# A change to a kernel

A Trainium2 kernel in raw Bass. Each change is traced through the code before it is run; then its result is given, and at the end why.

## The inputs

From the reference program:

~~~python
kernel_name = 'mk_gnn_ffn_d1_gnn_r8_933d51'
~~~

The reference program's inputs, by name, type and shape:

~~~text
x: float32 [1250, 512]
src: int32 [20000]
dst: int32 [20000]
L0_gnn_W_self: float32 [512, 512]
L0_gnn_W_neigh: float32 [512, 512]
L0_gnn_b: float32 [512]
L0_ffn_w_gate: float32 [1408, 512]
L0_ffn_w_up: float32 [1408, 512]
L0_ffn_w_down: float32 [512, 1408]
~~~

## The kernel

This version passes the check below. Parts that the changes do not touch are left out, as marked.

~~~python
from contextlib import ExitStack
import concourse.bass as bass
from concourse import mybir
F32 = mybir.dt.float32
F32R = mybir.dt.float32r
BF16 = mybir.dt.bfloat16
U16 = mybir.dt.uint16
I32 = mybir.dt.int32
# ... lines 9 to 15 stand in the diff
Q_EPS = 1e-5
SLOPE = 0.01
def gnn_ffn(nc, x, src, dst, w_self, w_neigh, bias, w_gate, w_up, w_down, out):
    N, D = x.shape
    E = src.shape[0]
    F = w_gate.shape[0]
    TP = 125
    NT = N // TP
    KD = D // P
    NF = F // P
# ... lines 26 to 40 stand in the diff
    CW = 512
    base = 17408
# ... lines 43 to 49 stand in the diff
        base += -(-size // 32) * 32
    assert base <= 229368, base
    used = {"small": 0}
    def place(name, shape, dt, region, offset=0):
        return nc.alloc_sbuf_tensor_at(name, shape, dt, offset=at[region] + offset)
    def small(name, shape, dt):
        width = {F32: 4, F32R: 4, I32: 4, BF16: 2, U16: 2}[dt]
        for n in shape[1:]:
            width *= n
        o = used["small"]
        used["small"] = o + -(-width // 32) * 32
        assert used["small"] <= 13184, 0
        return place(name, shape, dt, "small", o)
    x_sb = place("x_sb", [TP, NT, D], F32, "x")
    tq_gu = place("tq_gu", [P, 2 * NF, D], BF16, "tq_gu")
    tq_d = place("tq_d", [P, KD, F], BF16, "tq_d")
    xnT = place("xnT", [P, NT, D], F32, "xz")
# ... lines 67 to 79 stand in the diff
    e_i = place("e_i", [P, 4, P], I32, "a")
    e_f = place("e_f", [P, 4, P], F32, "a", 4 * P * 4)
    x1_hi = place("x1_hi", [P, NT, KD, TQ], F32R, "w")
    x1_lo = place("x1_lo", [P, NT, KD * P], F32R, "xz")
    h_slots = 4
    h_hi = place("h_hi", [P, h_slots, CW], F32R, "y")
    h_lo = place("h_lo", [P, h_slots, CW], F32R, "y", h_slots * CW * 4)
    g_acc = place("g_acc", [P, 2, CW], F32, "y", 8 * CW * 4)
    u_acc = place("u_acc", [P, 2, CW], F32, "y", 10 * CW * 4)
    sg = place("sg", [P, 2, CW], F32, "y", 12 * CW * 4)
    hh = place("hh", [P, 2, CW], F32, "y", 14 * CW * 4)
# ... lines 91 to 95 left out
    assert 16 * CW * 4 <= at["a"] - at["y"] and NT * KD * TQ * 4 <= at["y"] - at["w"]
    ident = small("ident", [P, P], F32)
    ident_b = small("ident_b", [P, P], BF16)
    ones = small("ones", [P, P], F32)
    ones_r = small("ones_r", [P, 2], F32R)
    eps = small("eps", [P, 1], F32)
    iota = small("iota", [P, 512], U16)
    win0 = small("win0", [P, NCP], F32)
    dst_f = small("dst_f", [P, NCP], F32)
    src_hi = small("src_hi", [P, NCP], F32)
# ... lines 106 to 112 stand in the diff
    nscale = small("nscale", [P, 132], F32)
    thr = small("thr", [P, 132], F32)
    bn = small("bn", [P, NT, 6], F32)
    mv = small("mv", [P, NT, 2], F32)
    sd = small("sd", [P, NT], F32)
    rs = small("rs", [P, NT], F32)
    rdeg = small("rdeg", [P, NT], F32)
    ss = small("ss", [P, NT], F32)
    nrm = small("nrm", [P, NT], F32)
    inv = small("inv", [P, NT], F32)
# ... lines 123 to 131 left out
    with ExitStack() as ctx:
        bank = [ctx.enter_context(nc.psum_tensor(f"bank{i}", [P, 512], F32)) for i in range(8)]
        def bf(i):
            return bank[i][:, :].bitcast(BF16)
        def sem(name):
            return ctx.enter_context(nc.semaphore(name))
        const_done = sem("const_done")
        edges_in = sem("edges_in")
        LN_GROUPS = [(0, 1), (1, 2), (2, 4), (4, NT)]
        x_in = [sem(f"x_in{a}") for a, _ in LN_GROUPS]
        w_neigh_in = sem("w_neigh_in")
        w_self_in = sem("w_self_in")
        bias_in = sem("bias_in")
        raw_in = [sem(f"raw_in{i}") for i in range(RAWS)]
        out_done = sem("out_done")
        prep = sem("prep")
        edges_T = sem("edges_T")
# ... lines 149 to 157 left out
        yhi_done = sem("yhi_done")
        ylo_done = sem("ylo_done")
        z_out = sem("z_out")
        z_done = sem("z_done")
# ... lines 162 to 167 stand in the diff
        scales = sem("scales")
        nscales = sem("nscales")
        ternary = sem("ternary")
        SLOTS = 8 * NT
        FIRST = 6
        def chunks_in(slot):
# ... lines 174 to 185 stand in the diff
        for w in (w_gate, w_up):
            for f in range(NF):
                loads.append((w[f * P:(f + 1) * P, :], KD))
        down_loads = [(2, 4), (2, 8), (3, 0), (3, 4), (3, 8), (2, 0)] + [(o, f) for o in (0, 1) for f in (0, 4, 8)]
# ... lines 190 to 194 left out
        assert (2 * NF + 4) * P * 2 >= SBS * SB * P * 2
        job_load = [(l, i) for l, (_, n) in enumerate(loads) for i in range(n)]
        JOBS = len(job_load)
# ... lines 198 to 216 left out
        GB, GC = 50, 32
# ... lines 218 to 228 left out
        hsum = sem("hsum")
# ... lines 230 to 242 left out
        xlo_done = sem("xlo_done")
        NL = len(loads) - LOADS1
        def down_jobs(n):
            lo, hi = (LOADS1 + max(0, min(NL, 3 * i // 2)) for i in (n, n + 1))
# ... lines 247 to 323 left out
        def hh_of(u):
            return (hh[:, u % 2, :] if u < NU - 1 else bank[7])[:, 0:width(u)]
        def took_sem(u, what):
            return act_took if by_act(u, what) else dve_took
        def bank_of(u, what):
            return bank[RING[index[u, what] % len(RING)]]
        def nodes_of(u):
            a, b = CT[UNITS[u][1]]
            return slice(a * TQ, b * TQ)
        def job_of(u, what):
            f, k = UNITS[u][0], int(what[1])
# ... lines 335 to 342 stand in the diff
                        cs = bass.ds(q * GC, GC)
                        dve.drain()
                        nc.vector.tensor_scalar(tmp[:, 0:GC], dst_f[:, cs], blk0[:, bass.ds(k, 1)], None, ALU.subtract)
                        dve.drain()
                        nc.vector.tensor_scalar(win0[:, 0:GC], tmp[:, 0:GC], 0.0, None, ALU.is_ge)
                        dve.drain()
                        nc.vector.scalar_tensor_tensor(out=win0[:, 0:GC], in0=tmp[:, 0:GC], scalar=float(GB - 1),
                                                       in1=win0[:, 0:GC], op0=ALU.is_le, op1=ALU.mult)
                        nc.vector.scalar_tensor_tensor(out=key[:, 0:GC], in0=src_hi[:, cs], scalar=float(GB),
                                                       in1=tmp[:, 0:GC], op0=ALU.mult, op1=ALU.add)
# ... lines 353 to 361 left out
                        for j in range(GC):
                            dve.wait_ge(gen_used, 1 + done + j)
                            nc.vector.tensor_scalar(src_gen[:, 0:TP], iota[:, 0:TP], tmp[:, j:j + 1], None, ALU.is_equal)
                            nc.vector.tensor_scalar(hot_gen[:, 0:NT * GB], iota[:, 0:NT * GB], key[:, j:j + 1], None,
                                                    ALU.is_equal).then_inc(gen_hot, 1)
                    dve.wait_ge(gen_used, 1 + (k + 1) * (GQ * GC))
                    for s in range(NT):
                        last = nc.vector.tensor_scalar(a_t[:, s, bass.ds(k * GB, GB)], bank[7][0:TP, s * GB:(s + 1) * GB],
                                                       1.0, None, ALU.mult)
                    last.then_inc(gen_out, 1)
# ... lines 372 to 375 left out
        def degree_row(c):
            a, b = DEG[c]
            n = (b - a) * TP + (b - a) % 2
            for s in range(NT):
                last = nc.tensor.matmul(bank[7][0:2, 0:n], ones_r[0:TP, :], a_t[:, s, a * TP:a * TP + n],
                                        start=s == 0, stop=s == NT - 1)
            return last
        def degree_columns(c):
            a, b = DEG[c]
            for t in range(a, b):
                last = nc.tensor.matmul(bank[7][0:TP, DEG_COL + t:DEG_COL + t + 1], deg_row[0:1, (t - a) * TP:(t - a + 1) * TP],
                                        ones[0:1, 0:1], start=True, stop=True, skip_group_check=True)
            return last
        def general_pe(pe, any_outside):
            with pe.If(any_outside):
                pe.wait_ge(deg_row_out, 2)
                pe.sem_inc(gen_used, 1)
                with pe.Fori(0, GK) as k:
# ... lines 394 to 398 left out
                    with pe.Fori(1, GQ) as q:
                        for j in range(GC):
                            pe.wait_ge(gen_hot, (k * GQ + q) * GC + j + 1)
                            nc.tensor.matmul(bank[7][0:TP, 0:NT * GB], src_gen[:, 0:TP], hot_gen[:, 0:NT * GB],
                                             start=False, stop=False, skip_group_check=True).then_inc(gen_used, 1)
                pe.wait_ge(gen_out, 1 + GK)
                for c in range(2):
                    degree_row(c).then_inc(gen_sum, 1)
                    pe.wait_ge(gen_taken, c + 1)
                    last = degree_columns(c)
                last.then_inc(gen_sum, 1)
        block = ctx.enter_context(nc.Block())
        @block.sync
        def _(sp):
            def load_x(g):
                a, b = LN_GROUPS[g]
                rows = x[a * TP:b * TP, :].rearrange("(t p) d -> p t d", p=TP)
                sp.dma_start(x_sb[0:112, a:b, :], rows[0:112]).then_inc(x_in[g], 16)
                sp.dma_start(x_sb[112:TP, a:b, :], rows[112:TP]).then_inc(x_in[g], 16)
            load_x(0)
            sp.dma_start(w_sb[:, :, 0:D], w_neigh.rearrange("(k p) n -> p k n", p=P)).then_inc(w_neigh_in, 16)
            sp.wait_ge(const_done, 1)
            for i, v in enumerate((src, dst)):
                sp.dma_start(e_i[:, 2 * i, :], v[0:P * P].rearrange("(c e) -> c e", e=P)).then_inc(edges_in, 16)
                n = E // P - P
                sp.dma_start(e_i[0:n, 2 * i + 1, :], v[P * P:(P + n) * P].rearrange("(c e) -> c e", e=P)).then_inc(edges_in, 16)
                sp.dma_start(e_i[n:n + 1, 2 * i + 1, 0:E - (P + n) * P],
                             v[(P + n) * P:E].rearrange("(c e) -> c e", c=1)).then_inc(edges_in, 16)
            load_x(1)
            sp.dma_start(w_sb[:, :, D:2 * D], w_self.rearrange("(k p) n -> p k n", p=P)).then_inc(w_self_in, 16)
            load_x(2)
            load_x(3)
            sp.dma_start(bias_b[:, :], bias.rearrange("(a n) -> a n", a=1).to_broadcast([P, D])).then_inc(bias_in, 16)
            for l, (w, n) in enumerate(loads):
                if l >= RAWS:
                    sp.wait_ge(ternary, load_end[l - RAWS])
                sp.dma_start(raw[:, l % RAWS, 0:n * P], w).then_inc(raw_in[l % RAWS], 16)
            for t, what in pieces:
                if what == "O":
                    if by_act(t, what):
                        sp.wait_ge(d_added, added[t, what])
                    else:
                        sp.wait_ge(dve_took, took[t, what])
                    sp.dma_start(out[t * TP:t * TP + 112, :], x_sb[0:112, t, :]).then_inc(out_done, 16)
                    if out_of[t] != NU - 1:
                        sp.dma_start(out[t * TP + 112:(t + 1) * TP, :], x_sb[112:TP, t, :]).then_inc(out_done, 16)
            sp.wait_ge(out_done, 32 * NT)
        @block.gpsimd
        def _(pool):
            nc.gpsimd.memset(e_i[:], -1).then_inc(const_done, 1)
            nc.gpsimd.memset(ident[:], 1.0).then_inc(const_done, 1)
            nc.gpsimd.memset(ident_b[:], 1.0).then_inc(const_done, 1)
            pool.wait_ge(const_done, 3)
# ... lines 452 to 459 stand in the diff
                           allow_small_or_imprecise_dtypes=True).then_inc(const_done, 1)
# ... lines 461 to 466 stand in the diff
                nc.gpsimd.tensor_scalar(thr[:, js], absum[:, js], 0.5 / P, 0.5 * Q_EPS, ALU.mult, ALU.add).then_inc(scales, 1)
# ... lines 468 to 474 stand in the diff
            for l in range(LOADS1, len(loads)):
                scales_of(l)
            nc.gpsimd.tensor_scalar(nscale[:], absum[:], 1.0 / P, Q_EPS, ALU.mult, ALU.add).then_inc(nscales, 1)
            def add_down(u, what):
# ... lines 479 to 483 left out
                to = acc[:, int(what[1]), nodes_of(u)]
                nc.gpsimd.tensor_tensor(to, to, d_one[:, o, slot, 0:width(u)], ALU.add).then_inc(d_added, 1)
            for n in range(NU + LAG):
                if 1 <= n < NU:
# ... lines 488 to 493 left out
                    nc.gpsimd.tensor_tensor(hh[:, u % 2, 0:w], sg[:, u % 2, 0:w], u_acc[:, u % 2, 0:w], ALU.mult).then_inc(h_done, 1)
                if (n - LAG, "D1") in added:
                    add_down(n - LAG, "D1")
                if 1 <= n < NU:
# ... lines 498 to 502 left out
                    nc.gpsimd.tensor_tensor(h_lo[:, u % h_slots, 0:w], hh[:, u % 2, 0:w], h_hi[:, u % h_slots, 0:w].bitcast(F32),
                                            ALU.subtract).then_inc(hlo_done, 1)
                if (n - LAG, "D3") in added:
                    add_down(n - LAG, "D3")
                for p in added:
                    if p[1] == "O" and turn_of[p] == n:
                        o, slot = stage[p]
                        pool.wait_ge(act_took, took[p])
                        nc.gpsimd.tensor_tensor(x_sb[:, p[0], :], x_sb[:, p[0], :], d_one[0:TP, o, slot, 0:D],
                                                ALU.add).then_inc(d_added, 1)
        @block.scalar
        def _(act):
            def layernorm_root(g, ready, var, sdev, done):
                a, b = g
                act.wait_ge(ready, b)
# ... lines 518 to 524 stand in the diff
            def batches_in(slot):
                cs = chunks_in(slot + 3)
                return [c // SB for c in cs if c % SB == 0]
            def abs_of(j):
                l, i = job_load[j]
                act.wait_ge(raw_in[l % RAWS], 16 * (l // RAWS + 1))
                if i == 0 and l >= MAGS:
                    act.wait_ge(ternary, load_end[l - MAGS])
                if j == JOBS1:
                    act.wait_ge(rdeg_done, 1)
                nc.scalar.activation(mag_of(j), raw_of(j), ACT.Abs, accum_out=absum[:, j:j + 1]).then_inc(abs_done, 1)
            def degree_out(c):
                n = (DEG[c][1] - DEG[c][0]) * TP
                act.wait_ge(deg_rows, c + 1)
                nc.scalar.activation(deg_row[:, 0:n], bank[7][0:2, 0:n], ACT.Copy).then_inc(deg_row_out, 1)
            act.wait_ge(const_done, 11)
# ... lines 541 to 547 stand in the diff
                    nc.scalar.activation(nrm[:, 0:1], eps[:], ACT.Sqrt)
                    layernorm_root(LN_GROUPS[0], stats, mv, sd, root)
                    act.wait_ge(xn_T, 1)
                    nc.scalar.activation(xnT[:, 0, 0:KD * TP], bank[3][:, 0:KD * TP], ACT.Copy).then_inc(xnT_done, 1)
# ... lines 552 to 556 left out
                if i == 6 and t < NT:
                    act.wait_ge(y_ready, t + 1)
                    nc.scalar.activation(y_hi[:, t, :], bank[4 + t % 2][0:TP, :], ACT.Copy).then_inc(yhi_done, 1)
                if i == 2 and 1 <= t <= NT:
                    act.wait_ge(z_ready, t)
                    nc.scalar.activation(z[:, t - 1, :], bank[6][0:TP, :], ACT.Copy).then_inc(z_out, 1)
                if i == 5 and t + 1 < NT:
                    act.wait_ge(xn_T, t + 2)
                    nc.scalar.activation(xnT[:, t + 1, 0:KD * TP], bank[3][:, 0:KD * TP], ACT.Copy).then_inc(xnT_done, 1)
                if slot < SLOTS:
# ... lines 567 to 578 stand in the diff
                act.wait_ge(stats1, t + 1)
                nc.scalar.activation(sd1[0:TP, t:t + 1], mv1[0:TP, t:t + 1, 1], ACT.Sqrt, bias=eps[0:TP, :]).then_inc(root1, 1)
            def normalize1(t):
                act.wait_ge(rstd1, 2 * t + 2)
# ... lines 583 to 586 left out
            def x1_high(t):
                act.wait_ge(x1n_T, t + 1)
                if t == 8:
                    act.wait_ge(ternary, JOBS)
                nc.scalar.activation(x1_hi[:, t, :, :].rearrange("p k s -> p (k s)"), x1_bank(t)[:, 0:KD * TQ],
                                     ACT.Copy).then_inc(xhi_done, 1)
            def ternary_out(f, down):
# ... lines 594 to 599 left out
                else:
                    nc.scalar.activation(t_d[:, t_slot[f], :], bf(7)[:, 0:D], ACT.Sign).then_inc(t_done, 1)
            for n in range(NT):
# ... lines 603 to 608 left out
                nc.scalar.activation(bank[3][0:TP, :], z[:, n, :], ACT.Square, accum_out=ss[0:TP, n:n + 1]).then_inc(squares, 1)
# ... lines 610 to 688 left out
        def _(dve):
            steps = [0]
            def link(ins):
                steps[0] += 1
                ins.then_inc(prep, 1)
                dve.wait_ge(prep, steps[0])
            def normalize(t):
                if t >= 2:
                    dve.wait_ge(xn_T, t - 1)
                nc.vector.tensor_scalar(xn[0:TP, t % 2, :], x_sb[:, t, :], mv[0:TP, t, 0:1], rs[0:TP, t:t + 1],
                                        ALU.subtract, ALU.mult).then_inc(normed, 1)
# ... lines 700 to 711 left out
            def ternary_of(j):
                dve.wait_ge(scales, job_load[j][0] + 1)
                nc.vector.scalar_tensor_tensor(out=tq_of(j), in0=mag_of(j), scalar=thr[:, j:j + 1], in1=raw_of(j),
                                               op0=ALU.is_gt, op1=ALU.mult).then_inc(ternary, 1)
            dve.wait_ge(const_done, 11)
            nc.vector.tensor_copy(ones_r[:], ones[:, 0:2]).then_inc(prep, 1)
            steps[0] += 1
            statistics(LN_GROUPS[0])
            reciprocals(0)
            normalize(0)
            dve.wait_ge(edges_in, 96)
            nc.vector.tensor_copy(e_f[:], e_i[:]).then_inc(prep, 1)
# ... lines 724 to 747 stand in the diff
                    statistics(LN_GROUPS[2])
                if slot == 7:
                    reciprocals(2)
                if slot == 10:
# ... lines 752 to 756 left out
                if i == 2 and 1 <= t <= NT:
                    dve.wait_ge(yhi_done, t)
                    if t - 1 == NT - MAGS:
                        dve.wait_ge(ternary, JOBS1)
                    nc.vector.tensor_tensor(y_lo[:, t - 1, :], bank[4 + (t - 1) % 2][0:TP, :],
                                            y_hi[:, t - 1, :].bitcast(F32), ALU.subtract).then_inc(ylo_done, 1)
                if slot < SLOTS:
                    for c in chunks_in(slot + 1):
                        if c % SB == 0:
                            b, n = c // SB, min(SB, NC - c)
                            dve.wait_ge(src_wide, b + 1)
# ... lines 768 to 776 stand in the diff
            def inverse_degrees(a, b, columns, step):
                dve.wait_ge(deg_ready, columns)
                nc.vector.tensor_scalar(rs[0:TP, a:b], bank[7][0:TP, DEG_COL + a:DEG_COL + b], 1.0, None, ALU.max).then_inc(rdeg_done, 1)
                dve.wait_ge(rdeg_done, step + 1)
                nc.vector.reciprocal(rdeg[0:TP, a:b], rs[0:TP, a:b]).then_inc(rdeg_done, 1)
                dve.wait_ge(rdeg_done, step + 2)
            inverse_degrees(0, DEG[1][1], 2, 0)
            def neighbour_sum(t):
                dve.wait_ge(n_ready, t + 1)
                dve.wait_ge(z_done, t + 1)
                nc.vector.scalar_tensor_tensor(out=z[:, t, :], in0=bank[4 + t % 2][0:TP, :], scalar=rdeg[0:TP, t:t + 1],
                                               in1=z[:, t, :], op0=ALU.mult, op1=ALU.add).then_inc(hsum, 1)
            def leak(t):
                dve.wait_ge(hsum, t + 1)
                nc.vector.scalar_tensor_tensor(out=z[:, t, :], in0=z[:, t, :], scalar=SLOPE, in1=z[:, t, :],
                                               op0=ALU.mult, op1=ALU.max).then_inc(leaky, 1)
            def residual(t, between=None):
# ... lines 794 to 800 left out
                nc.vector.scalar_tensor_tensor(out=x_sb[:, t, :], in0=z[:, t, :], scalar=inv[0:TP, t:t + 1],
                                               in1=x_sb[:, t, :], op0=ALU.mult, op1=ALU.add).then_inc(x1_done, 1)
# ... lines 803 to 833 left out
            def take(u, what):
                w, k, j = width(u), int(what[1]), job_of(u, what)
                to = {"G": g_acc[:, u % 2, 0:w], "U": u_acc[:, u % 2, 0:w], "D": acc[:, k, nodes_of(u)]}[what[0]]
# ... lines 837 to 858 left out
            for n in range(NU + LAG):
                for what in TURN:
# ... lines 861 to 865 left out
                    if n == NU - 1 and what == "U3":
# ... lines 867 to 869 left out
                        nc.vector.tensor_tensor(hh_of(n), sg_of(n), u_acc[:, n % 2, 0:width(n)], ALU.mult).then_inc(h_done, 1)
# ... lines 871 to 878 left out
                for t, what in pieces:
                    if what == "O" and n == turn_of[t, what] and not by_act(t, what):
                        dve.wait_ge(piece_ready, index[t, what] + 1)
                        nc.vector.tensor_tensor(x_sb[:, t, :], bank_of(t, what)[0:TP, :], x_sb[:, t, :],
                                                ALU.add).then_inc(dve_took, 1)
        @block.tensor
        def _(pe):
            def transpose_xn(t, ready, to, done, n=TP):
                pe.wait_ge(ready, t + 1)
                for k in range(KD):
                    last = nc.tensor.transpose(to[:, k * n:(k + 1) * n], xn[0:n, t % 2, k * P:(k + 1) * P], ident[0:n, 0:n])
# ... lines 890 to 908 stand in the diff
                t, i = divmod(slot, 8)
                if i == 0:
                    pe.wait_ge(xnT_done, t + 1)
# ... lines 912 to 919 stand in the diff
                    pe.wait_ge(z_out, t)
                if slot == 4:
                    pe.wait_ge(w_self_in, 16)
                if slot == 1:
# ... lines 924 to 933 stand in the diff
                                        start=k == 0, stop=k == KD - 1)
                if k == KD - 1:
                    last.then_inc(z_ready if half else y_ready, 1)
                if i == 4 and t + 1 < NT:
                    transpose_xn(t + 1, normed, bank[3], xn_T)
                for c in chunks_in(slot):
# ... lines 940 to 946 stand in the diff
                    pe.wait_ge(deg_row_out, c + 1)
                    degree_columns(c).then_inc(deg_ready, 1)
            def ternary_in(f, down):
                pe.wait_ge(ternary, JOBS if down else JOBS1)
                if not down:
                    for a in range(2):
                        for k in range(KD):
                            last = nc.tensor.transpose(bf(7)[:, a * D + k * P:a * D + (k + 1) * P],
                                                       tq_gu[:, a * NF + f, k * P:(k + 1) * P], ident_b[:])
                else:
                    for o in range(KD):
                        last = nc.tensor.transpose(bf(7)[:, o * P:(o + 1) * P], tq_d[:, o, f * P:(f + 1) * P], ident_b[:])
# ... lines 959 to 965 stand in the diff
                    if n == 0:
                        pe.wait_ge(ylo_done, s + 1)
                    for y in (y_hi, y_lo):
                        last = nc.tensor.matmul(bank[4 + n % 2][0:TP, :], a_t[:, s, n * TP:(n + 1) * TP], y[:, s, :],
# ... lines 970 to 976 stand in the diff
                    pe.wait_ge(deg_row_out, 3)
                    degree_columns(2).then_inc(deg_ready, 1)
                if 3 <= n:
                    t = n - 3
                    if t >= 2:
                        pe.wait_ge(xlo_done, t - 1)
# ... lines 983 to 986 left out
            def through_bank7(e):
# ... lines 988 to 990 left out
                else:
                    pe.wait_ge(xlo_done, through7[i - 1][1] + 1)
                if e[0] == "T":
                    ternary_in(e[1], e[2])
                else:
                    transpose_xn(e[1], normed1, bank[7], x1n_T, TQ)
            for i, (u, what) in enumerate(pieces):
                if i >= len(RING):
# ... lines 999 to 1005 stand in the diff
                    pe.wait_ge(dve_took, took[v, "D0"])
                    for o in range(1, KD):
                        if by_act(v, f"D{o}"):
                            pe.wait_ge(d_added, added[v, f"D{o}"])
                    for k in range(KD):
                        last = nc.tensor.transpose(bank_of(u, what)[0:TP, k * P:(k + 1) * P], acc[:, k, u * TQ:u * TQ + TP], ident[:])
                    last.then_inc(piece_ready, 1)
                    continue
# ... lines 1014 to 1016 left out
                if what == "G0":
                    if f == 0:
                        pe.wait_ge(xlo_done, b)
# ... lines 1020 to 1025 left out
                if what[0] == "D":
                    w = t_d[:, t_slot[f], k * P:(k + 1) * P]
                    to = bank_of(u, what)[:, 0:width(u)]
                    parts = (h_hi[:, u % h_slots, 0:width(u)], h_lo[:, u % h_slots, 0:width(u)])
                else:
                    w = t_gu[:, t_slot[f], int(what[0] == "U"), k * P:(k + 1) * P]
                    to = bank_of(u, what)[:, 0:width(u)].rearrange("p (t s) -> p t s", s=TQ)
                    parts = (x1_hi[:, a:b, k, :], x1_lo[:, a:b, k * TQ:(k + 1) * TQ])
                for h in range(2):
                    last = nc.tensor.matmul(to, w, parts[h], start=h == 0, stop=h == 1)
# ... lines 1036 to 1054 left out
~~~

## The check

Each version is built for the chip and then run in the instruction-level simulator with its race detector on. The run must end, and the outputs must be finite and agree with the reference within bounds. A version can fail by a data race, a semaphore race, a deadlock, NaN or inf, wrong values, a read of memory that it has not written, or a refusal by the build. The simulator fills memory that was never written with NaN and refuses most reads of bytes that still belong to an earlier tile.

## Change 1, to the kernel above

~~~diff
--- before.py
+++ after.py
@@ -9,7 +9,7 @@
 ALU = mybir.AluOpType
 ACT = mybir.ActivationFunctionType
 P = 128
-WIN = 40
+WIN = 50
 ROUND = 12582912.0
 LN_EPS = 1e-5
 NORM_EPS = 1e-12
@@ -26,15 +26,21 @@
     NC = -(-E // P)
     NCP = 160
     EPD = E // N
-    STEP = P // EPD
-    LEAD = (WIN - STEP) // 2
-    NB = -(-N // WIN)
-    assert (N, D, E, F) == (TP * NT, 512, EPD * N, 1408) and NC == 157 and WIN % STEP == 0
-    HOT = 5
+    SC = 5
+    NB = 1 + NC // SC
+    LASTB = N - WIN
+    WINS = [(0, 14), (4, 22), (11, 31), (18, 40), (24, 50)]
+    WINS_0 = [(0, 14), (4, 30)]
+    WINS_N = [(8, 31), (17, 38), (26, 45), (35, 50), (45, 50)]
+    HOTW = NT * max(b - a for a, b in WINS)
+    assert (N, D, E, F) == (TP * NT, 512, EPD * N, 1408) and NC == 157 == 2 + SC * (NB - 1) and NT * WIN <= 512
+    HOT = 7
     RW = 4 * P
     RAWS = 4
     DEG = [(0, 3), (3, 6), (6, NT)]
     DEG_SLOT = [36, 57]
+    DEG_BLOCKS = [11, 20]
+    CHECK, FLAG = 20, 27
     DEG_COL = 500
     TQ = 126
     CT = [(0, 3), (3, 6), (6, NT)]
@@ -43,7 +49,7 @@
     at = {}
     for name, size in (
         ("x", NT * D * 4), ("tq_gu", 2 * NF * D * 2), ("tq_d", KD * F * 2), ("xz", NT * D * 4), ("raw", RAWS * RW * 4),
-        ("w", KD * 2 * D * 4), ("hot", HOT * NT * WIN * 2 + 96), ("y", 2 * NT * D * 4), ("a", NT * N * 4),
+        ("w", KD * 2 * D * 4), ("hot", 4096), ("y", 2 * NT * D * 4), ("a", NT * N * 4),
         ("xn", 2 * D * 4), ("small", 13184),
     ):
         at[name] = base
@@ -67,13 +73,29 @@
     z = place("z", [TP, NT, D], F32, "xz")
     raw = place("raw", [P, RAWS, RW], F32, "raw")
     w_sb = place("w_sb", [P, KD, 2 * D], F32, "w")
-    hot_dst = place("hot_dst", [P, HOT, NT * WIN], BF16, "hot")
+    hot_dst = place("hot_dst", [P, HOT, HOTW], BF16, "hot")
+    assert HOT * HOTW * 2 <= 4096
     SB, SBS = 8, 3
     hot_src = place("hot_src", [P, SBS, SB, P], BF16, "tq_d")
     MAGS = 2
     mag_early = place("mag_early", [P, MAGS, RW], F32, "y", (2 * NT - MAGS) * D * 4)
     mag_late = place("mag_late", [P, MAGS, RW], F32, "hot")
-    assert RW == D and MAGS * RW * 4 <= HOT * NT * WIN * 2 + 96
+    assert RW == D and MAGS * RW * 4 <= 4096
+    wide = [NT * (b - a) for a, b in WINS]
+    offs = [SBS * SB * P * 2] + [9472 + sum(-(-2 * n // 32) * 32 for n in wide[1:j]) for j in range(1, SC)]
+    iota_w = [place(f"iota_w{j}", [P, wide[j]], U16, "tq_d", offs[j]) for j in range(SC)]
+    assert offs[0] + 2 * wide[0] <= 6656 and offs[-1] + 2 * wide[-1] <= KD * F * 2
+    row19, row20, row21 = (i * D * 2 for i in (19, 20, 21))
+    win_lo = place("win_lo", [P, NCP], F32, "tq_gu", row19)
+    win_hi = place("win_hi", [P, NCP], F32, "tq_gu", row20)
+    rel = place("rel", [P, NCP], F32, "tq_gu", row21)
+    base_f = place("base_f", [P, NB], F32, "tq_gu", row19 + 640)
+    base_i = place("base_i", [P, NB], I32, "tq_gu", row19 + 768)
+    gap_w = place("gap_w", [P, NB - 1], F32, "tq_gu", row20 + 640)
+    least = place("least", [P, NB - 1], F32, "tq_gu", row20 + 768)
+    gap = place("gap", [P, NB - 1], F32, "tq_gu", row21 + 640)
+    gap_ok = place("gap_ok", [P, NB - 1], F32, "tq_gu", row21 + 768)
+    inside = place("inside", [P, 2], F32, "tq_gu", row21 + 896)
     y_hi = place("y_hi", [TP, NT, D], F32R, "y")
     y_lo = place("y_lo", [TP, NT, D], F32R, "y", NT * D * 4)
     a_t = place("a_t", [TP, NT, N], F32R, "a")
@@ -106,7 +128,6 @@
     src_lo = small("src_lo", [P, NCP], F32)
     key = small("key", [P, NCP], F32)
     tmp = small("tmp", [P, NCP], F32)
-    inside = small("inside", [P, 1], F32)
     flag = small("flag", [P, 1], I32)
     bias_b = small("bias_b", [P, D], F32)
     absum = small("absum", [P, 132], F32)
@@ -162,6 +183,10 @@
         src_wide = sem("src_wide")
         hot_made = sem("hot_made")
         hot_used = sem("hot_used")
+        zeroed = sem("zeroed")
+        rows_set = sem("rows_set")
+        checked = sem("checked")
+        joined = sem("joined")
         block_done = sem("block_done")
         block_out = sem("block_out")
         abs_done = sem("abs_done")
@@ -174,12 +199,14 @@
             def upto(s):
                 return 0 if s < FIRST else min(NC, -(-NC * (s - FIRST + 1) // (SLOTS - FIRST)))
             return range(upto(slot - 1), upto(slot))
+        first_chunk = [0] + [2 + SC * (k - 1) for k in range(1, NB)]
+        last_chunk = [c - 1 for c in first_chunk[1:]] + [NC - 1]
         def window(c):
-            k, off = divmod(STEP * c - LEAD, WIN)
-            parts = [(k, off, 0, WIN - off), (k + 1, 0, WIN - off, off)]
-            return [p for p in parts if 0 <= p[0] < NB and p[3]]
-        first_chunk = [min(c for c in range(NC) if any(p[0] == k for p in window(c))) for k in range(NB)]
-        last_chunk = [max(c for c in range(NC) if any(p[0] == k for p in window(c))) for k in range(NB)]
+            k = max(k for k in range(NB) if first_chunk[k] <= c)
+            return k, *(WINS_0 if k == 0 else WINS_N if k == NB - 1 else WINS)[c - first_chunk[k]]
+        def chunk_used(c):
+            k = window(c)[0]
+            return (block_done, k + 1) if c == last_chunk[k] else (hot_used, c + 1 - k)
         def blocks_ending(slot):
             return [k for k in range(NB) if last_chunk[k] in chunks_in(slot)]
         loads = []
@@ -335,8 +362,8 @@
             return {"G": KD * f + k, "U": KD * (NF + f) + k, "D": 2 * KD * NF + down_order.index((k, f))}[what[0]]
         def general_dve(dve, any_outside):
             with dve.If(any_outside):
-                dve.wait_ge(block_out, NB)
-                dve.wait_ge(hot_used, NC - 1)
+                dve.wait_ge(block_out, NB - 1)
+                dve.wait_ge(block_done, NB)
                 dve.sem_inc(gen_out, 1)
                 with dve.Fori(0, GK) as k:
                     with dve.Fori(0, GQ) as q:
@@ -452,8 +479,7 @@
             for m in (ident, ident_b):
                 nc.gpsimd.affine_select(out=m[:], in_=m[:], compare_op=ALU.is_equal, fill=0.0, base=0,
                                         pattern=[[-1, P]], channel_multiplier=1).then_inc(const_done, 1)
-            nc.gpsimd.iota(win0[:], pattern=[[STEP, NCP]], base=-LEAD, channel_multiplier=0,
-                           allow_small_or_imprecise_dtypes=True).then_inc(const_done, 1)
+            nc.gpsimd.memset(win0[:], 0.0).then_inc(const_done, 1)
             nc.gpsimd.iota(iota[:], pattern=[[1, 512]], base=0, channel_multiplier=0,
                            allow_small_or_imprecise_dtypes=True).then_inc(const_done, 1)
             nc.gpsimd.iota(blk0[:], pattern=[[GB, GK]], base=0, channel_multiplier=0,
@@ -461,6 +487,27 @@
             nc.gpsimd.memset(ones[:], 1.0).then_inc(const_done, 1)
             nc.gpsimd.memset(eps[:], LN_EPS).then_inc(const_done, 1)
             nc.gpsimd.memset(xn[:], 0.0).then_inc(const_done, 1)
+            for j, (lo, hi) in enumerate(WINS):
+                nc.gpsimd.iota(iota_w[j][:], pattern=[[WIN, NT], [1, hi - lo]], base=lo, channel_multiplier=0,
+                               allow_small_or_imprecise_dtypes=True).then_inc(rows_set, 1)
+            nc.gpsimd.memset(a_t[:, :, LASTB:N].bitcast(F32), 0.0).then_inc(zeroed, 1)
+            nc.gpsimd.memset(base_f[:, 0:1], 0.0).then_inc(zeroed, 1)
+            nc.gpsimd.memset(base_f[:, NB - 1:NB], float(LASTB)).then_inc(zeroed, 1)
+            for k, wins in ((0, WINS_0), (NB - 1, WINS_N)):
+                for j, (lo, hi) in enumerate(wins):
+                    c = first_chunk[k] + j
+                    nc.gpsimd.memset(win_lo[:, c:c + 1], float(lo)).then_inc(rows_set, 1)
+                    nc.gpsimd.memset(win_hi[:, c:c + 1], float(hi - 1)).then_inc(rows_set, 1)
+            for j, (lo, hi) in enumerate(WINS):
+                cs = slice(first_chunk[1] + j, first_chunk[NB - 1], SC)
+                nc.gpsimd.memset(win_lo[:, cs], float(lo)).then_inc(rows_set, 1)
+                nc.gpsimd.memset(win_hi[:, cs], float(hi - 1)).then_inc(rows_set, 1)
+            nc.gpsimd.memset(gap_w[:], WIN - 1.0).then_inc(rows_set, 1)
+            nc.gpsimd.memset(least[:], 0.0).then_inc(rows_set, 1)
+            pool.wait_ge(rows_set, SC + 2 * (len(WINS_0) + len(WINS_N) + SC) + 2)
+            nc.gpsimd.memset(gap_w[:, 0:1], WINS_0[-1][1] - 1.0).then_inc(rows_set, 1)
+            for c, k in enumerate(DEG_BLOCKS):
+                nc.gpsimd.memset(least[:, k - 1:k], DEG[c][1] * TP + 1.0).then_inc(rows_set, 1)
             def scales_of(l):
                 js = slice(load_end[l] - loads[l][1], load_end[l])
                 pool.wait_ge(abs_done, load_end[l])
@@ -468,7 +515,7 @@
             for l in range(LOADS1):
                 scales_of(l)
             pool.wait_ge(bias_in, 16)
-            pool.wait_ge(block_out, NB)
+            pool.wait_ge(joined, NB - 1)
             for t in range(NT):
                 pool.wait_ge(z_out, t + 1)
                 nc.gpsimd.tensor_tensor(z[:, t, :], z[:, t, :], bias_b[0:TP, :], ALU.add).then_inc(z_done, 1)
@@ -518,7 +565,7 @@
                 nc.scalar.activation(sdev[0:TP, a:b], var[0:TP, a:b, 1], ACT.Sqrt, bias=eps[0:TP, :]).then_inc(done, 1)
             def spread_src(b):
                 if b >= SBS:
-                    act.wait_ge(hot_used, SB * (b - SBS + 1))
+                    act.wait_ge(*chunk_used(SB * (b - SBS + 1) - 1))
                 n = min(SB, NC - SB * b)
                 nc.scalar.activation(hot_src[:, b % SBS, 0:n, 0:TP],
                                      src_lo[:, SB * b:SB * b + n, None].to_broadcast([P, n, TP]), ACT.Copy).then_inc(src_wide, 1)
@@ -541,7 +588,12 @@
             for slot in range(SLOTS + 8):
                 t, i = divmod(slot, 8)
                 if slot == FIRST - 3:
-                    act.wait_ge(prep, 6)
+                    act.wait_ge(prep, 5)
+                if slot == FIRST + 1:
+                    act.wait_ge(prep, 9)
+                    _, bases = nc.values_load_multi_w_load_instructions(
+                        base_i[0:1, :], engines=[act.engine], min_val=0, max_val=LASTB,
+                        skip_runtime_bounds_check_because="base_f is clamped to 0..LASTB on the chip")
                 for b in batches_in(slot):
                     spread_src(b)
                 if slot == 0:
@@ -567,12 +619,16 @@
                     for j in jobs_in(slot, 6):
                         abs_of(j)
                     for k in blocks_ending(slot):
+                        if k == NB - 1:
+                            continue
                         act.wait_ge(block_done, k + 1)
-                        n = min(WIN, N - k * WIN)
-                        nc.scalar.activation(
-                            a_t[:, :, k * WIN:k * WIN + n],
-                            bank[k % 3][0:TP, 0:NT * WIN].rearrange("p (s d) -> p s d", d=WIN)[:, :, 0:n],
-                            ACT.Copy).then_inc(block_out, 1)
+                        if k == 0:
+                            act.wait_ge(zeroed, 3)
+                            to, cols = a_t[:, :, 0:WINS_0[-1][1]], slice(0, WINS_0[-1][1])
+                        else:
+                            to, cols = a_t[:, :, 1:N][:, :, bass.ds(bases[k], WIN - 1)], slice(1, WIN)
+                        nc.scalar.activation(to, bank[k % 3][0:TP, 0:NT * WIN].rearrange("p (s d) -> p s d", d=WIN)[:, :, cols],
+                                             ACT.Copy).then_inc(block_out, 1)
                     if slot - 1 in DEG_SLOT:
                         degree_out(DEG_SLOT.index(slot - 1))
             def root_of(t):
@@ -724,24 +780,56 @@
             steps[0] += 1
             statistics(LN_GROUPS[1])
             dve.wait_ge(edges_T, 1)
-            srcs, dsts = bank[5][:, 0:NCP], bank[5][:, NCP:2 * NCP]
-            nc.vector.tensor_copy(dst_f[:], dsts).then_inc(prep, 1)
-            steps[0] += 1
+            srcs, dsts, firsts = (bank[5][:, i * NCP:(i + 1) * NCP] for i in range(3))
             link(nc.vector.tensor_scalar(tmp[:], srcs, (TP - 1) / 2, 1.0 / TP, ALU.subtract, ALU.mult))
             link(nc.vector.tensor_scalar(src_hi[:], tmp[:], ROUND, ROUND, ALU.add, ALU.subtract))
             link(nc.vector.scalar_tensor_tensor(out=src_lo[:], in0=src_hi[:], scalar=-float(TP), in1=srcs, op0=ALU.mult, op1=ALU.add))
-            link(nc.vector.tensor_tensor(tmp[:], dst_f[:], win0[:], ALU.subtract))
-            link(nc.vector.tensor_scalar(key[:], tmp[:], 0.0, None, ALU.is_ge))
-            link(nc.vector.scalar_tensor_tensor(out=win0[:], in0=tmp[:], scalar=float(WIN - 1), in1=key[:], op0=ALU.is_le,
-                                                op1=ALU.mult, accum_out=inside[:]))
-            link(nc.vector.scalar_tensor_tensor(out=key[:], in0=src_hi[:], scalar=float(WIN), in1=tmp[:], op0=ALU.mult, op1=ALU.add))
-            link(nc.vector.scalar_tensor_tensor(out=tmp[:], in0=key[:], scalar=1.0, in1=win0[:], op0=ALU.add, op1=ALU.mult))
-            link(nc.vector.tensor_scalar(key[:], tmp[:], 1.0, None, ALU.subtract))
+            dve.wait_ge(zeroed, 3)
+            link(nc.vector.tensor_scalar(base_f[:, 1:NB - 1], firsts[:, first_chunk[1]:first_chunk[NB - 1]:SC], float(LASTB), 0.0,
+                                         ALU.min, ALU.max))
+            nc.vector.tensor_copy(rel[:, 0:first_chunk[1]], dsts[:, 0:first_chunk[1]]).then_inc(prep, 1)
+            steps[0] += 1
+            link(nc.vector.tensor_tensor(rel[:, first_chunk[1]:NC].rearrange("p (k j) -> p k j", j=SC),
+                                         dsts[:, first_chunk[1]:NC].rearrange("p (k j) -> p k j", j=SC),
+                                         base_f[:, 1:NB, None].to_broadcast([P, NB - 1, SC]), ALU.subtract))
+            nc.vector.tensor_copy(base_i[:], base_f[:]).then_inc(prep, 1)
+            steps[0] += 1
+            link(nc.vector.scalar_tensor_tensor(out=key[:, 0:NC], in0=src_hi[:, 0:NC], scalar=float(WIN), in1=rel[:, 0:NC],
+                                                op0=ALU.mult, op1=ALU.add))
+            link(nc.vector.tensor_copy(dst_f[:], dsts))
+            assert steps[0] == 11
             reciprocals(1)
             normalize(1)
-            dve.wait_ge(edges_T, 2)
-            link(nc.vector.tensor_scalar(flag[:], bank[5][:, 2 * NCP:2 * NCP + 1], float(E), None, ALU.is_lt))
-            any_outside = dve.value_load(flag[0:1, 0:1])
+            dve.wait_ge(rows_set, SC)
+            def check_windows():
+                dve.wait_ge(rows_set, SC + 2 * (len(WINS_0) + len(WINS_N) + SC) + 5)
+                cs = slice(0, first_chunk[NB - 2])
+                link(nc.vector.tensor_tensor(win_lo[:, 0:NC], rel[:, 0:NC], win_lo[:, 0:NC], ALU.subtract))
+                link(nc.vector.tensor_tensor(win_hi[:, 0:NC], win_hi[:, 0:NC], rel[:, 0:NC], ALU.subtract))
+                link(nc.vector.tensor_tensor(rel[:, 0:2], base_f[:, 1:2].to_broadcast([P, 2]), dst_f[:, 0:2], ALU.subtract))
+                cs = slice(first_chunk[1], first_chunk[NB - 2])
+                link(nc.vector.tensor_tensor(rel[:, cs].rearrange("p (k j) -> p k j", j=SC),
+                                             base_f[:, 2:NB - 1, None].to_broadcast([P, NB - 3, SC]),
+                                             dst_f[:, cs].rearrange("p (k j) -> p k j", j=SC), ALU.subtract))
+                cs = slice(0, first_chunk[NB - 2])
+                link(nc.vector.tensor_tensor(win_hi[:, cs], win_hi[:, cs], rel[:, cs], ALU.min))
+                link(nc.vector.tensor_tensor(win_lo[:, 0:NC], win_lo[:, 0:NC], win_hi[:, 0:NC], ALU.min))
+                link(nc.vector.tensor_scalar(win_hi[:, 0:NC], win_lo[:, 0:NC], 0.0, None, ALU.is_ge))
+                link(nc.vector.scalar_tensor_tensor(out=win_lo[:, 0:NC], in0=win_lo[:, 0:NC], scalar=0.0, in1=win_hi[:, 0:NC],
+                                                    op0=ALU.is_ge, op1=ALU.mult, accum_out=inside[:, 0:1]))
+                link(nc.vector.tensor_tensor(gap[:], base_f[:, 0:NB - 1], gap_w[:], ALU.add))
+                link(nc.vector.tensor_tensor(gap[:], gap[:], base_f[:, 1:NB], ALU.subtract))
+                link(nc.vector.tensor_tensor(least[:], base_f[:, 1:NB], least[:], ALU.subtract))
+                link(nc.vector.tensor_scalar(gap_ok[:], gap[:], 0.0, None, ALU.is_ge))
+                nc.vector.scalar_tensor_tensor(out=gap[:], in0=least[:], scalar=0.0, in1=gap_ok[:], op0=ALU.is_ge, op1=ALU.mult,
+                                               accum_out=inside[:, 1:2]).then_inc(checked, 1)
+            def join(k):
+                dve.wait_ge(block_done, k + 1)
+                dve.wait_ge(block_out, k)
+                cols = slice(0, 1) if k < NB - 1 else slice(WINS_N[0][0], WIN)
+                to = a_t[:, :, bass.ds(bases[k], 1)] if k < NB - 1 else a_t[:, :, LASTB + WINS_N[0][0]:N]
+                nc.vector.tensor_tensor(to, bank[k % 3][0:TP, 0:NT * WIN].rearrange("p (s d) -> p s d", d=WIN)[:, :, cols],
+                                        to.bitcast(F32), ALU.add).then_inc(joined, 1)
             for slot in range(SLOTS + 8):
                 t, i = divmod(slot, 8)
                 if slot == 5:
@@ -768,9 +856,28 @@
                             nc.vector.tensor_tensor(hot_src[:, b % SBS, 0:n, 0:TP], iota[:, None, 0:TP].to_broadcast([P, n, TP]),
                                                     hot_src[:, b % SBS, 0:n, 0:TP], ALU.is_equal)
                         if c >= HOT:
-                            dve.wait_ge(hot_used, c - HOT + 1)
-                        nc.vector.tensor_scalar(hot_dst[:, c % HOT, :], iota[:, 0:NT * WIN], key[:, c:c + 1], None,
-                                                ALU.is_equal).then_inc(hot_made, 1)
+                            dve.wait_ge(*chunk_used(c - HOT))
+                        k, lo, hi = window(c)
+                        numbers, to = iota_w[c - first_chunk[k]][:] if 0 < k < NB - 1 else None, hot_dst[:, c % HOT, 0:NT * (hi - lo)]
+                        if numbers is None:
+                            numbers = iota[:, 0:NT * WIN].rearrange("p (s d) -> p s d", d=WIN)[:, :, lo:hi]
+                            to = to.rearrange("p (s d) -> p s d", d=hi - lo)
+                        nc.vector.tensor_scalar(to, numbers, key[:, c:c + 1], None, ALU.is_equal).then_inc(hot_made, 1)
+                if slot == FIRST + 2:
+                    dve.wait_ge(prep, 9)
+                    _, bases = nc.values_load_multi_w_load_instructions(
+                        base_i[0:1, :], engines=[dve.engine], min_val=0, max_val=LASTB,
+                        skip_runtime_bounds_check_because="base_f is clamped to 0..LASTB on the chip")
+                for k in blocks_ending(slot - 2):
+                    if k:
+                        join(k)
+                if slot == CHECK:
+                    check_windows()
+                if slot == FLAG:
+                    dve.wait_ge(edges_T, 2)
+                    nc.vector.tensor_scalar(flag[:], bank[7][:, 0:1], float(E + P * (NB - 1)), None, ALU.is_lt).then_inc(checked, 1)
+                    dve.wait_ge(checked, 2)
+                    any_outside = dve.value_load(flag[0:1, 0:1])
                 for j in jobs_in(slot, 10):
                     ternary_of(j)
             general_dve(dve, any_outside)
@@ -890,19 +997,16 @@
                 last.then_inc(done, 1)
             def add_chunk(c):
                 pe.wait_ge(hot_made, c + 1)
-                parts = window(c)
-                for k, d0, w0, n in parts:
-                    if c == first_chunk[k] and k >= 3:
-                        pe.wait_ge(block_out, k - 2)
-                    last = nc.tensor.matmul(
-                        bank[k % 3][0:TP, 0:NT * WIN].rearrange("p (s d) -> p s d", d=WIN)[:, :, d0:d0 + n],
-                        hot_src[:, c // SB % SBS, c % SB, 0:TP],
-                        hot_dst[:, c % HOT, :].rearrange("p (s d) -> p s d", d=WIN)[:, :, w0:w0 + n],
-                        start=c == first_chunk[k], stop=c == last_chunk[k], skip_group_check=True)
-                    if c == last_chunk[k]:
-                        last.then_inc(block_done, 1)
-                    elif (k, d0, w0, n) == parts[-1]:
-                        last.then_inc(hot_used, 1)
+                k, lo, hi = window(c)
+                if c == first_chunk[k] and k >= 3:
+                    pe.wait_ge(block_out, k - 2)
+                    if k > 3:
+                        pe.wait_ge(joined, k - 3)
+                nc.tensor.matmul(bank[k % 3][0:TP, 0:NT * WIN].rearrange("p (s d) -> p s d", d=WIN)[:, :, lo:hi],
+                                 hot_src[:, c // SB % SBS, c % SB, 0:TP],
+                                 hot_dst[:, c % HOT, 0:NT * (hi - lo)].rearrange("p (s d) -> p s d", d=hi - lo),
+                                 start=c == first_chunk[k], stop=c == last_chunk[k],
+                                 skip_group_check=True).then_inc(block_done if c == last_chunk[k] else hot_used, 1)
             pe.wait_ge(const_done, 11)
             transpose_xn(0, normed, bank[3], xn_T)
             for slot in range(SLOTS):
@@ -912,8 +1016,7 @@
                     if t == 0:
                         pe.wait_ge(w_neigh_in, 16)
                     if t == 1:
-                        pe.wait_ge(prep, 13)
-                        any_outside = pe.value_load(flag[0:1, 0:1])
+                        pe.wait_ge(prep, 11)
                     if t >= 2:
                         pe.wait_ge(ylo_done, t - 1)
                 if i == 4 and t >= 1:
@@ -924,10 +1027,18 @@
                     pe.wait_ge(prep, 2)
                     for e, (rows, col) in enumerate(((P, 0), (32, P), (P, NCP), (32, NCP + P))):
                         last = nc.tensor.transpose(bank[5][:, col:col + rows], e_f[0:rows, e, :], ident[0:rows, 0:rows])
+                    for e, (rows, col) in enumerate(((P, 2 * NCP), (32, 2 * NCP + P))):
+                        last = nc.tensor.matmul(bank[5][:, col:col + rows], e_f[0:rows, 2 + e, 0:1].to_broadcast([rows, P]),
+                                                ident[0:rows, 0:rows], start=True, stop=True)
                     last.then_inc(edges_T, 1)
-                if slot == 5:
-                    pe.wait_ge(prep, 9)
-                    nc.tensor.matmul(bank[5][:, 2 * NCP:2 * NCP + 1], ones[:], inside[:], start=True, stop=True).then_inc(edges_T, 1)
+                if slot == CHECK + 3:
+                    pe.wait_ge(checked, 1)
+                    for i in range(2):
+                        last = nc.tensor.matmul(bank[7][:, 0:1], ones[:], inside[:, i:i + 1], start=i == 0, stop=i == 1)
+                    last.then_inc(edges_T, 1)
+                if slot == FLAG + 4:
+                    pe.wait_ge(checked, 2)
+                    any_outside = pe.value_load(flag[0:1, 0:1])
                 k, half = i % 4, i // 4
                 to = bank[6 if half else 4 + t % 2]
                 last = nc.tensor.matmul(to[0:TP, :], xnT[:, t, k * TP:(k + 1) * TP], w_sb[:, k, half * D:(half + 1) * D],
@@ -940,7 +1051,8 @@
                     add_chunk(c)
                 if slot in DEG_SLOT:
                     c = DEG_SLOT.index(slot)
-                    pe.wait_ge(block_out, -(-(DEG[c][1] * TP + 1) // WIN))
+                    pe.wait_ge(block_out, DEG_BLOCKS[c])
+                    pe.wait_ge(joined, DEG_BLOCKS[c] - 1)
                     degree_row(c).then_inc(deg_rows, 1)
                 if slot - 3 in DEG_SLOT:
                     c = DEG_SLOT.index(slot - 3)
@@ -959,7 +1071,8 @@
                 last.then_inc(t_ready, 1)
             general_pe(pe, any_outside)
             for n in range(NT):
-                pe.wait_ge(block_out, min(NB, -(-(n + 1) * TP // WIN)))
+                if n == 0:
+                    pe.wait_ge(joined, NB - 1)
                 if n >= 2:
                     pe.wait_ge(hsum, n - 1)
                 for s in range(NT):
@@ -970,7 +1083,6 @@
                                                 start=s == 0 and y is y_hi, stop=s == NT - 1 and y is y_lo)
                 last.then_inc(n_ready, 1)
                 if n == 0:
-                    pe.wait_ge(block_out, NB)
                     pe.wait_ge(rdeg_done, 1)
                     degree_row(2).then_inc(deg_rows, 1)
                 if n == 1:
@@ -999,7 +1111,7 @@
                     old = pieces[i - len(RING)]
                     pe.wait_ge(took_sem(*old), took[old])
                 else:
-                    pe.wait_ge(*{2: (block_out, NB), 6: (z_out, NT), 0: (xlo_done, 7), 1: (xlo_done, 6), 4: (hsum, NT - 1),
+                    pe.wait_ge(*{2: (joined, NB - 1), 6: (z_out, NT), 0: (xlo_done, 7), 1: (xlo_done, 6), 4: (hsum, NT - 1),
                                  3: (squares, NT), 5: (hsum, NT)}[RING[i]])
                 if what == "O":
                     v = out_of[u]
~~~

### Trace

1. Hunks in order.
- WIN goes 40→50. Adds SC, LASTB and the window tables; redefines NB; HOT 5→7; adds DEG_BLOCKS, CHECK and FLAG.
- Region "hot" becomes a fixed 4096 bytes.
- New tiles: `iota_w` in tq_d; win_lo, win_hi, rel, base_f, base_i, gap tiles and `inside` in tq_gu rows 19 to 21.
- Semaphores zeroed, rows_set, checked and joined are added.
- `window` and first/last chunk are rewritten, and `chunk_used` is added.
- general_dve waits change.
- Pool gains iotas and memsets, including `a_t[:, :, LASTB:N]`.
- ACT: spread_src wait, register bases, block output at a dynamic column.
- DVE: new edge preparation, check_windows, join, flag moved to bank 7.
- PE: one matmul per chunk, firsts in bank 5, flag matmul in bank 7, waits on joined.

2. Constants. NC is 157 and NT*WIN <= 512, so NT=10, N=1250, EPD=16, E=20000 fit the assertions. NB = 1+31 = 32 and 2+5*31 = 157. LASTB = 1200. HOTW = 10*26 = 260.

3. Space. The old hot size is 5*400*2+96 = 4096, so the total is unchanged. HOT*HOTW*2 = 3640 fits, and mag_late needs exactly 4096. iota_w: 6144+280 = 6424 <= 6656. The others start at 9472, 9856, 10272 and 10720, and the last ends at 11240 <= 11264. In tq_gu the last tile ends at 21*1024+904, inside row 21.

4. Do the scratch rows meet ternary output? Row 19 is the ninth w_up row, job 76 of the gate/up jobs. Checks run at slot 20, and DVE waits `edges_T, 2` at slot 27, which follows PE's read of `inside`. DVE itself writes the rows later. The exact jobs_in spread is left out, but the order of the rows puts these last.

5. Does the a_t memset hit e_i or e_f? They occupy the first 4096 bytes of "a". Row s=0, column 1200 starts at byte 4800. Disjoint.

6. prep counts: ones_r 1, e_f 2, tmp 3, src_hi 4, src_lo 5, base_f 6, rel copy 7, rel 8, base_i 9, key 10, dst_f 11. ACT's 5 covers src_lo, its 9 covers base_i, and PE's 11 covers the last read of bank 5. The unlinked copies are covered by the following waits, since DVE is FIFO.

7. Shapes. `firsts[:, 2:152:5]` has 30 columns for `base_f[:, 1:31]`. rel 2:157 is 31*5 against `base_f[:, 1:32]`. Bank 5 uses 480 of 512 columns. rows_set: 5+24+2 = 31 before pool's own wait, then 3 more make 34 = 5+24+5.

8. PSUM written bits. For k=1 the first matmul writes columns 0..13 with start, and later ones 4..21, 11..30, 18..39 and 24..49. Bits clear over the bank, so new columns overwrite and old ones add. All 50 are covered. Block 0 covers 0..29 and ACT reads 0..29. Block 31 covers 8..49 and join reads 8..49.

9. chunk_used. For c=2 (k=1) it waits hot_used 2: chunk 0 and chunk 2 are the non-last ones, so this is right. For c=1 it is block_done 1. For c=100 (k=20, first chunk 97, last 101) it is hot_used 81: 101 chunks less 20 block ends. Right.

10. Values in a_t. Block k writes base+1..base+49 by ACT; join adds column base. With sorted dst, block k-1 has nothing beyond base_k, so the overwrite loses zeros only. join(k) waits `block_out, k`, so block k-1 has written that column. Block 31 is added onto columns zeroed by pool or written by block 30. base + 1 + 48 <= 1249. Block 30's dst may pass 1200, and the add keeps them. Inputs outside the windows go to the general path: the flag compares with E + 128*31.

11. Deadlock? Block 10 ends with chunk 51. upto(29) = 51 and upto(30) = 54, so slot 30. Its join is at DVE slot 32, and PE's degree row needs it at slot 36. Making chunk 59 for slot 33 needs chunk 52, which PE does at slot 30. First chunk of block 3 is 12 (slot 11, since upto(11) = 13) and waits block_out 1, made at ACT slot 6. Block 4 starts at 17 and waits joined 1, DVE slot 10. No cycle. The last join is at slot 81, inside 88.

12. Registers before use: ACT loads at slot 7; block 1 ends at slot 8 (chunk 6, upto(8) = 7). DVE loads at slot 8 and join(1) is at slot 10. PE's any_outside is loaded at slot 31, before general_pe.

13. Degrees. degree_row(0) reads columns 0..375 after block_out 11 and joined 10. `least` demands base_11 >= 376; the average is 6656/16 = 416. For 20: 12416/16 = 776 against 751. Later writes stay clear.

14. Reads of the block's bank: who orders ACT and DVE? ACT does `act.wait_ge(block_done, k + 1)` and reads `bank[k % 3]` columns 1..49. DVE does `dve.wait_ge(block_done, k + 1)` and `dve.wait_ge(block_out, k)`, then reads the same bank, column 0. For k=1, block_out 1 is block 0's output only. Both may start as soon as PE's block_done reaches 2.

15. Does another DVE wait imply ACT's output of block k? For k=1 ACT reads in its slot 8 and DVE joins in slot 10. hot waits are PE increments: PE reaches those without block_out 2 until chunk 22. `yhi_done, 1` at slot 10 comes from ACT slot 6. DVE's jobs lag ACT's by 4 slots, and the first comes after the join in slot 10. None covers ACT slot 8. The two-slot distance is program position, not a semaphore.

16. Does it matter with two reads? The PSUM page of the Trainium skill says ScalarE and VectorE on one bank and quadrant collide, reads against reads included, at disjoint columns too. This is an unordered bank access for k = 1 to 30. k=31 has no ACT read, so it is clean. PE's reuse waits for both readers, so write-after-read is closed.

17. Remaining places. Bank 7 column 0: DVE's flag read precedes checked 2, which PE awaits before degree_row at slot 36. RING bank 2 waits joined 31. general_dve follows its own joins and block_out 31. All closed.

18. Weighing. Arithmetic, counts, space and waits agree throughout. One fault remains: ACT's output copy and DVE's join of the same block read one PSUM bank with no order. Its effect depends on whether read against read counts as a conflict in the detector; nothing else comes before it. The forecast is a data race through the bank conflict, with a pass close behind.

Verdict before the run: it fails with a data race (chance of passing: 48 in 100).

### Result

The version failed with a data race.

~~~text
RaceCondition: Single-core race (core 0)
WRITE(a_t_77) without proper synchronization with prior op WRITE(a_t_77) which is Activation instruction #12, but this WRITE is only synchronized with Activation instructions through #8.
Prior Instruction I-801 : ACT Activation wait:S[zeroed]>=3 out=[dt.float32r@a_t_77_set:[[12500, 125], [1250, 10], [1, 30]]] in=[dt.float32@bank0_set:[[512, 125], [50, 10], [1, 30]], 0, 1, 0] func=ActivationFunctionType.Copy  update:S[block_out]++1
Current Instruction I-881 : ACT Activation out=[dt.float32r@a_t_77_set:R[Activation_tmp_879][[12500, 125], [1250, 10], [1, 49]]] in=[dt.float32@bank1_set+1:[[512, 125], [50, 10], [1, 49]], 0, 1, 0] func=ActivationFunctionType.Copy  update:S[block_out]++1
~~~

## Trying a fix

The message sets ACT's copy of block 1 (I-881, 49 columns from a register start) against ACT's copy of block 0 (I-801, instruction #12, columns 0..29); the later write is synchronized only through #8. `first_chunk[1]` is 2, so with about 8 columns per chunk `bases[1]` is near 16, and the write from `bases[1] + 1` meets columns up to 29. Consecutive windows overlap likewise, where the old copies were disjoint. The `bass.ds(bases[k], WIN - 1)` line set this off: nothing waits for the previous copy to complete. A repair needs `block_out` at k before copy k. Steps 14 to 16 found a separate gap, a shared bank read by ACT and `join`; `join` should wait for block k's own copy, with 31 as the cap.

~~~diff
--- before.py
+++ after.py
@@ -627,4 +627,5 @@
                             to, cols = a_t[:, :, 0:WINS_0[-1][1]], slice(0, WINS_0[-1][1])
                         else:
+                            act.wait_ge(block_out, k)
                             to, cols = a_t[:, :, 1:N][:, :, bass.ds(bases[k], WIN - 1)], slice(1, WIN)
                         nc.scalar.activation(to, bank[k % 3][0:TP, 0:NT * WIN].rearrange("p (s d) -> p s d", d=WIN)[:, :, cols],
@@ -826,5 +827,5 @@
             def join(k):
                 dve.wait_ge(block_done, k + 1)
-                dve.wait_ge(block_out, k)
+                dve.wait_ge(block_out, min(k + 1, NB - 1))
                 cols = slice(0, 1) if k < NB - 1 else slice(WINS_N[0][0], WIN)
                 to = a_t[:, :, bass.ds(bases[k], 1)] if k < NB - 1 else a_t[:, :, LASTB + WINS_N[0][0]:N]
~~~

Before copy k, exactly k earlier copies have raised `block_out`, so the wait orders every overlapping pair on ACT. `join(k)` stands two slots after the copy it now awaits, and block 31 still asks for 31, so no cycle appears. Space and counts stay. The risk is a hidden fault: a detector that takes each register-addressed write as the whole of `a_t` would next object to the joins or the degree reads. A pass is the likelier outcome. Chance of passing: 73 in 100.

The patched version stopped with an error in the simulator.

~~~text
RuntimeError: I-4771: start=False matmul into bank4 outside an open accumulation group in that PSUM bank (none started, already stopped, or the data belongs to another group): missing start=True?
~~~

### A second try, on top of the first

The first fault is gone: no race on `a_t` is reported, and another fault that it hid now shows. I-4771 is a matmul into bank4 with start=False and no open group. In PE's slot loop `t, i = divmod(slot, 8)` gives t=2, i=7 at slot CHECK + 3 = 23. The added `for i in range(2):` around the `inside` matmuls then leaves i=1. So `k, half = i % 4, i // 4` gives 1, 0 instead of 3, 1, and `to` becomes bank[4] instead of bank[6]. The matmul runs with `start=k == 0` false after bank 4's group was stopped at i=3; z's last term and the `z_ready` increment are lost too. A repair must keep the slot's `i`; a new loop name does so. No other printed slot loop overwrites its `i`.

~~~diff
--- before.py
+++ after.py
@@ -1035,6 +1035,6 @@
                 if slot == CHECK + 3:
                     pe.wait_ge(checked, 1)
-                    for i in range(2):
-                        last = nc.tensor.matmul(bank[7][:, 0:1], ones[:], inside[:, i:i + 1], start=i == 0, stop=i == 1)
+                    for r in range(2):
+                        last = nc.tensor.matmul(bank[7][:, 0:1], ones[:], inside[:, r:r + 1], start=r == 0, stop=r == 1)
                     last.then_inc(edges_T, 1)
                 if slot == FLAG + 4:
~~~

With `r` as the loop name, slot 23 keeps i=7: its matmul goes to bank 6 with k=3, closes z's group and raises `z_ready` for t=2. The two flag matmuls stay as they were, and no count changes. The remaining risk lies after slot 23: the flag, the degree reads, the last join, and left-out lines that place ternary output near the scratch tiles. The arithmetic for the printed ones holds, so a pass is expected. Chance of passing: 83 in 100.

The patched version passed the check.

The pass confirms that both faults are gone: the overlapping copies and the lost slot index. The patched version was not run on a chip. It cures them and keeps the change whole; it gives up any overlap of one block copy with the next, and of `join` with its block's copy. The `join` hunk was never run alone, and no message named that bank pair, so its effect on the check is not proven.

## Why change 1 failed

The deciding rule comes from the first message: two overlapping writes by two ACT instructions need a wait that covers the first one's completion, or an explicit drain, between them. Before the change the copies went to `k * WIN`, which are disjoint columns, so no such wait was needed. ACT's wait on `block_done` is a PE count and says nothing of ACT's copy of the block just before, and block 1's copy must land last on the shared columns. `act.wait_ge(block_out, k)` makes each later block wait for all earlier ones.

The second rule comes from the second message: the simulator refuses a matmul with start=False and without `skip_group_check=True` that has no open accumulation group in its bank. The kernel kept to it while `i` still held the slot's index when `k`, `half` and `to` were computed.

Chip harm from the first fault is unclear. The Trainium skill's TensorE page calls ScalarE's queue strict FIFO, and its ScalarE page has back-to-back ACTIVATEs overlapping by about 93 ns; whether two writes could land out of order stays open here. The second fault gives wrong sums and a missing `z_ready` wherever it runs.

The trace in hindsight. The forecast of a data race was right, but by a wrong cause: steps 14 to 16 blame ACT and DVE reading one bank, while the message pairs two ACT writes. Step 10 saw the overlap and took the order for granted.

Step 11, "No cycle", is false: with `z_ready` skipped at slot 23, ACT would wait for it at slot 26 and PE for `z_out` 3 at slot 28. The second run stopped earlier, at the matmul. Step 15, "until chunk 22", is false: block 4 waits `block_out` 2 at chunk 17. Step 18, "One fault remains", is false: the write fault and the index fault stood beside the bank pair.

The bank pair is ordered in the patched version by `min(k + 1, NB - 1)`; whether the checker objects to it stays open. Step 4 rests on left-out `jobs_in` lines.

To carry over. When fixed, disjoint destinations become overlapping ones at register offsets, check that each write is ordered after the completion of the earlier writes that it may overlap, even on one engine; and check that a new inner loop does not reuse an index read after it.
